# A change to a kernel

A Trainium2 kernel in Tile. Each change is traced through the code before it is run; then its result is given, and at the end why.

## The reference

~~~python
import numpy as np
import jax
import jax.numpy as jnp
def _softmax(x, axis=-1):
    return jax.nn.softmax(x, axis=axis)
def _gelu(x):
    return jax.nn.gelu(x, approximate=True)
def _silu(x):
    return jax.nn.silu(x)
def _sigmoid(x):
    return jax.nn.sigmoid(x)
def _layernorm(x, axis=-1, eps=1e-5):
    m = jnp.mean(x, axis=axis, keepdims=True)
    v = jnp.var(x, axis=axis, keepdims=True)
    return (x - m) / jnp.sqrt(v + eps)
def _scatter_add(tgt, idx, src, axis=0):
    return tgt.at[idx].add(src)
def _segment_sum(src, seg, n):
    return jax.ops.segment_sum(src, seg, n)
kernel_name = 'mk_adj_resnorm_d1_adj_256_13a3ee'
def setup_inputs(seed: int = 0):
    np.random.seed(seed)
    _w = jnp.asarray
    def _rec_inputs():
        import jax
        import jax.numpy as jnp
        _gk = jax.random.key(seed)
        x = 7.22e-05 + 1 * jax.random.normal(jax.random.fold_in(_gk, 1), (8, 4096, 256), jnp.float32)
        _w = (1.0 + jnp.arange(4096, dtype=jnp.float32)) ** -0.5
        _w = _w / _w.mean()
        _pij = jnp.clip(0.00195312 * _w[:, None] * _w[None, :], 0.0, 1.0)
        _a = jax.random.uniform(jax.random.fold_in(_gk, 2), (4096, 4096)) < _pij
        _a = jnp.logical_or(_a, jnp.swapaxes(_a, -1, -2))
        _a = jnp.logical_or(_a, jnp.eye(4096, dtype=bool))
        _af = _a.astype(jnp.float32)
        _af = _af * jax.random.uniform(jax.random.fold_in(_gk, 3), (4096, 4096), jnp.float32, 0.05, 0.119748)
        adj = _af
        return x, adj
    x, adj = _rec_inputs()
    def _L0_gnn_setup():
        import jax, jax.numpy as jnp
        import numpy as np
        B, N, F_IN, F_OUT = (8, 4096, 256, 256)
        key = jax.random.key(seed)
        k1, k2, k3 = jax.random.split(key, 3)
        H = jax.random.normal(k1, (B, N, F_IN), dtype=jnp.float32)
        W = jax.random.normal(k2, (F_IN, F_OUT), dtype=jnp.float32) * (1.0 / np.sqrt(F_IN))
        A = jax.random.normal(k3, (N, N), dtype=jnp.float32) * (1.414 * np.sqrt(2.0 / (N + N)))
        return {'H': H, 'W': W, 'A': A}
    _L0_gnn_all = _L0_gnn_setup()
    _L0_gnn_in = {k: v for k, v in _L0_gnn_all.items() if k in ('W', )}
    del _L0_gnn_all
    return {
        "x": x,
        "adj": adj,
        "L0_gnn_W": _L0_gnn_in["W"],
    }
def reference(x, adj, L0_gnn_W):
    import jax
    import jax.numpy as jnp
    def _L0_gnn_ref(H, W, A):
        import jax, jax.numpy as jnp
        import numpy as np
        B, N, F_IN, F_OUT = (8, 4096, 256, 256)
        HW = jnp.einsum('bnf,fo->bno', H, W)
        A_norm = jax.nn.relu((A + A.T) * 0.5)
        D = jnp.sum(A_norm, axis=1)
        D_safe = jnp.where(D > 0, D, 1.0)
        d_inv_sqrt = jnp.where(D > 0, D_safe ** (-0.5), 0.0)
        DAD = d_inv_sqrt[:, None] * A_norm * d_inv_sqrt[None, :]
        L_norm = jnp.eye(N, dtype=H.dtype) - DAD
        out = jnp.einsum('nm,bmo->bno', L_norm, HW)
        return jax.nn.relu(out)
    x = _layernorm(x + _L0_gnn_ref(x, L0_gnn_W, adj), axis=-1)
    return x
~~~

## The kernel

This version passes the check below. Parts that the changes do not touch are left out, as marked.

~~~python
from contextlib import ExitStack, nullcontext
from itertools import chain, groupby
import concourse.bass as bass
import concourse.tile as tile
from concourse import mybir
from concourse.masks import make_identity
from concourse._compat import with_exitstack
F32 = mybir.dt.float32
AF = mybir.ActivationFunctionType
ALU = mybir.AluOpType
AX = mybir.AxisListType
BF16 = mybir.dt.bfloat16
I32 = mybir.dt.int32
U32 = mybir.dt.uint32
U8 = mybir.dt.uint8
KINDS = [15, 1, 4, 2, 8, 16, 64, 32, 128, 240, 51, 204, 60, 195, 0]
SEQ = [*range(1, 10), 0, *range(10, 16)]
HUBS = [2] * 16
CAPS = [
    [3, 4, 3, 3, 3, 2, 3, 3, 2, 3, 3, 3, 3, 3, 11],
    [3, 3, 3, 3, 3, 3, 3, 2, 2, 2, 2, 2, 3, 3, 6],
    [3, 3, 3, 3, 2, 2, 2, 2, 3, 3, 2, 2, 2, 2, 4],
    [3, 2, 3, 2, 3, 2, 2, 3, 2, 2, 2, 2, 2, 2, 4],
    [2, 2, 3, 3, 3, 3, 3, 2, 2, 2, 2, 2, 2, 2, 2],
    [3, 2, 2, 3, 2, 3, 2, 3, 2, 3, 2, 2, 1, 1, 2],
    [2, 3, 3, 3, 2, 3, 2, 2, 3, 3, 1, 1, 1, 1, 2],
    [2, 3, 3, 2, 3, 2, 3, 3, 2, 2, 1, 1, 1, 1, 2],
    [2, 2, 3, 3, 3, 3, 2, 3, 3, 2, 1, 1, 1, 1, 1],
    [2, 3, 2, 3, 3, 3, 2, 2, 3, 2, 1, 1, 1, 1, 1],
    [2, 3, 2, 2, 2, 2, 2, 3, 2, 1, 1, 1, 1, 1, 2],
    [2, 2, 2, 2, 3, 2, 3, 3, 3, 1, 1, 1, 1, 1, 1],
    [2, 2, 2, 2, 3, 3, 3, 2, 2, 1, 1, 1, 1, 1, 1],
    [2, 2, 2, 2, 2, 2, 2, 2, 2, 2, 1, 1, 1, 1, 1],
    [2, 2, 2, 2, 2, 2, 2, 2, 2, 2, 1, 1, 1, 1, 1],
    [2, 3, 3, 3, 3, 0, 0, 0, 0, 0, 0, 0, 0, 0, 0],
]
FIRST = [
    [9, 12, 0, 6, 3, 19, 16, 21, 24, 26, 44, 30, 47, 50, 33],
    [12, 0, 3, 9, 6, 21, 18, 24, 16, 26, 28, 30, 41, 32, 35],
    [5, 11, 0, 8, 3, 22, 24, 14, 19, 16, 28, 26, 36, 30, 32],
    [7, 2, 4, 0, 10, 19, 17, 14, 21, 23, 32, 36, 26, 34, 28],
    [0, 2, 4, 7, 10, 14, 17, 20, 22, 24, 26, 28, 30, 32, 34],
    [9, 4, 2, 6, 0, 22, 20, 17, 12, 14, 28, 26, 33, 32, 30],
    [11, 0, 8, 5, 3, 19, 25, 17, 14, 22, 31, 33, 32, 30, 28],
    [8, 0, 3, 6, 10, 24, 14, 17, 22, 20, 26, 28, 29, 27, 30],
    [11, 3, 0, 8, 5, 14, 19, 21, 24, 17, 30, 32, 29, 28, 31],
    [8, 5, 0, 2, 10, 16, 24, 22, 19, 14, 28, 30, 26, 29, 27],
    [4, 8, 6, 2, 0, 16, 18, 12, 20, 15, 22, 24, 23, 27, 25],
    [0, 4, 6, 2, 8, 21, 12, 18, 15, 23, 25, 27, 26, 28, 24],
    [0, 2, 6, 4, 8, 16, 12, 21, 19, 15, 24, 28, 26, 25, 27],
    [2, 4, 6, 8, 0, 16, 18, 10, 14, 12, 20, 22, 21, 24, 23],
    [2, 6, 0, 4, 8, 14, 10, 16, 12, 18, 22, 24, 23, 20, 21],
    [12, 0, 3, 6, 9, 14, 14, 14, 14, 14, 14, 14, 14, 14, 14],
# ... lines 54 to 62 left out
):
    nc = tc.nc
    B, N, F = x.shape
    FO = w.shape[1]
    P = 128
    S = 512
    A = S // P
    NS = N // S
    NB = N // P
    FC = F // P
    G = B * FO
    NU = NB // 2
    Q = 64
    E = 32
    QU = P // E
    NE = 2 * QU
    HOLD = 10
    RING = 12
    REACH = 8
    LONG = 28
    EPS = 1e-5
    NK = len(KINDS)
    L = 64
    mid = KINDS.index(16), KINDS.index(51)
    NL = NK - 1
    def blocks(u):
        return min(2, NB - 1 - 2 * u)
    def upto_tile(u, ks):
        return max((FIRST[u][k] + CAPS[u][k] + 1) // 2 for k in ks)
    tiles = [upto_tile(u, range(NK)) for u in range(NU)]
    def owners(u, t):
        kinds_at = [k for k in range(NK) for s in (2 * t, 2 * t + 1) if FIRST[u][k] <= s < FIRST[u][k] + CAPS[u][k]]
        masks = [KINDS[k] or 255 for k in kinds_at]
        if all(m & (m - 1) == 0 for m in masks):
            return ALONE
        both = blocks(u) == 2
        return max(2 if both and m & 15 and m >> QU else int(m & 15 == 0) for m in masks)
    ALONE = 3
    owner = [[owners(u, t) for t in range(tiles[u])] for u in range(NU)]
    alone = [[t for t in range(tiles[u]) if owner[u][t] == ALONE] for u in range(NU)]
    tmax = max(tiles)
    const = ctx.enter_context(tc.tile_pool(name="const", bufs=1))
    dram = ctx.enter_context(tc.tile_pool(name="dram", bufs=1, space=bass.MemoryType.DRAM))
    ident = const.tile([P, P], F32, name="ident")
    make_identity(nc, ident)
    w_sb = const.tile([P, FC, FO], F32, name="w_sb")
    nc.scalar.dma_start(w_sb, w.rearrange("(c p) o -> p c o", p=P))
    uses = const.tile([P, NB, N // E], U8, name="uses")
    part = const.tile([P, NB, NS], F32, name="part")
    neg_half = const.tile([P, NB], F32, name="neg_half")
    nc.vector.memset(neg_half, -0.5)
    e = const.tile([P, NB], F32, name="e")
    r = const.tile([P, NB], F32, name="r")
    minus_r = const.tile([P, NB], F32, name="minus_r")
    a_dram = dram.tile([N + 1, N], F32, name="a_dram")
    g_dram = dram.tile([N + 1, G], F32, name="g_dram")
    zero = const.tile([NB, P], F32, name="zero")
# ... lines 120 to 122 left out
    psum = ctx.enter_context(tc.tile_pool(name="psum", bufs=4, space=bass.MemoryType.PSUM))
    ipool = ctx.enter_context(tc.tile_pool(name="ipool", bufs=2))
    lists = {}
    lower = const.tile([P, P], BF16, name="lower")
    ones = const.tile([P, P], BF16, name="ones")
# ... lines 128 to 131 left out
    iota_q = const.tile([P, P], F32, name="iota_q")
# ... lines 133 to 135 left out
    iota_p = const.tile([P, 1], F32, name="iota_p")
# ... lines 137 to 139 left out
    jval = const.tile([P, NB], F32, name="jval")
# ... lines 141 to 143 left out
    carry = const.tile([P, NL, NB], BF16, name="carry")
    nc.vector.memset(carry, 1.0)
    nc.vector.memset(carry[:, :, 0:1], 0.0)
    kinds = const.tile([P, NL], F32, name="kinds")
    limit = const.tile([P, NU, NL], F32, name="limit")
    base = const.tile([P, NU, NL], F32, name="base")
    singles, pairs, whole = slice(1, 1 + NE), slice(10, 14), slice(0, 10, 9)
    codes = [1, *KINDS[singles], 2, 17, 68, 20, 65]
    for k in range(NL):
        nc.gpsimd.memset(kinds[:, k : k + 1], float(codes[k]))
    group_of = const.tile([P, NU, max(map(len, alone))], BF16, name="group_of")
    nc.vector.memset(group_of, 0.0)
    flags = []
    def constants(u):
        with tc.issue_after(flags[-1]):
            set_constants(u)
    def set_constants(u):
        for k in range(NL):
            nc.gpsimd.memset(limit[:, u, k : k + 1], float(CAPS[u][k] * L))
            nc.gpsimd.memset(base[:, u, k : k + 1], float(FIRST[u][k] * L + 1))
        for n, t in enumerate(alone[u]):
            for i in range(2):
                for k in range(1, 1 + NE):
                    if FIRST[u][k] <= 2 * t + i < FIRST[u][k] + CAPS[u][k]:
                        g = QU * (2 * u + 1) + KINDS[k].bit_length() - 1
                        nc.gpsimd.memset(group_of[i * L : (i + 1) * L, u, n : n + 1], float(g))
    own = const.tile([P, NE, 2], F32, name="own")
    nc.vector.memset(own, 0.0)
    for s in range(NE):
        h = slice((s % QU) * E, (s % QU + 1) * E)
        nc.vector.memset(own[h, s, s // QU : s // QU + 1], 1.0)
    chained = const.tile([P, NE], F32, name="chained")
    nc.vector.memset(chained, 1.0)
    nc.vector.memset(chained.rearrange("p (b k) -> p b k", b=2)[:, :, 0:1], 0.0)
    over = const.tile([P, NU], F32, name="over")
    plan = {}
    def scan(tot, low, n, name):
        incl = ipool.tile([P, n], F32, tag=f"incl{n}", name=f"incl_{name}", bufs=1)
        nc.vector.tensor_tensor_scan(
            incl, carry.rearrange("p k m -> p (k m)")[:, :n], tot, 0.0, ALU.mult, ALU.add
        )
        pos = ipool.tile([P, n], F32, tag=f"pos{n}", name=f"pos_{name}", bufs=1)
        nc.vector.tensor_sub(pos, incl, tot)
        nc.vector.tensor_add(pos, pos, low)
        return pos, incl
    def patterns(u):
        def t(shape, name, dtype=F32, **kw):
            return ipool.tile(shape, dtype, tag=name, name=f"{name}_{u}", **kw)
        def weave(out, pairs_of, by):
            nc.vector.scalar_tensor_tensor(out, pairs_of[:, :, 1], by, pairs_of[:, :, 0], ALU.mult, ALU.add)
# ... lines 194 to 207 left out
        two = t([P, QU, NB], "two", bufs=1)
# ... lines 209 to 231 left out
        plan[u] = pat, kind
    def count(u, tot, low):
        kind = plan[u][1].rearrange("p k m -> p (k m)")
        nc.tensor.matmul(tot, lhsT=ones, rhs=kind, start=True, stop=True)
        nc.tensor.matmul(low, lhsT=lower, rhs=kind, start=True, stop=True)
    def place(u, tot, low):
# ... lines 238 to 241 left out
        total = ipool.tile([P, NL], F32, tag="total", name=f"total_{u}", bufs=1)
        nc.vector.tensor_copy(total, incl.rearrange("p (k m) -> p k m", k=NL)[:, :, NB - 1])
        free = ipool.tile([P, NL], F32, tag="free", name=f"free_{u}", bufs=1)
        nc.vector.tensor_tensor(free, total, limit[:, u], ALU.min)
        nc.vector.tensor_add(free, free, base[:, u])
        ends = ipool.tile([P, NL], F32, tag="ends", name=f"ends_{u}", bufs=1)
        nc.vector.tensor_add(ends, base[:, u], limit[:, u])
        upper = ipool.tile([P, NL], F32, tag="upper", name=f"upper_{u}", bufs=1)
        nc.vector.tensor_copy(upper, limit[:, u])
        nc.vector.tensor_tensor(total, total, limit[:, u], ALU.max)
        upto = ipool.tile([P, 3, NE], F32, tag="upto", name=f"upto_{u}", bufs=1)
        nc.vector.tensor_copy(upto[:, 0], limit[:, u, singles])
        off = ipool.tile([P, 3, NE], F32, tag="off", name=f"off_{u}", bufs=1)
        nc.vector.tensor_copy(off[:, 0], base[:, u, singles])
        wants = ipool.tile([P, NE], F32, tag="wants", name=f"wants_{u}", bufs=1)
        reach = ipool.tile([P, NE], F32, tag="reach", name=f"reach_{u}", bufs=1)
        def offer(s, chain, to):
            def by(a):
                return a.rearrange("p (b r i) -> p " + chain, b=2, r=2)
            def each(a):
                a = a.rearrange("p (b i) -> p b i", b=2) if chain == "b i r" else a
                return a.unsqueeze(len(a.shape))
# ... lines 264 to 287 left out
        fits = ipool.tile([P, NL, NB], F32, tag=f"incl{NL * NB}", name=f"fits_{u}", bufs=1)
# ... lines 289 to 291 left out
        step = ipool.tile([P, 2, NE], F32, tag="step", name=f"step_{u}", bufs=1)
        nc.vector.tensor_sub(step, off[:, 1:], off[:, :2])
        for s in range(2):
            more = ipool.tile([P, NE, NB], F32, tag="used" if s else "way", name=f"more_{u}_{s}", bufs=1)
# ... lines 296 to 310 left out
        slot = ipool.tile([P, NB], F32, tag="slot", name=f"slot_{u}", bufs=4)
        nc.vector.tensor_reduce(slot, pos.rearrange("p k m -> p m k"), AX.X, ALU.add)
        none = ipool.tile([P, NB], F32, tag="none", name=f"none_{u}", bufs=1)
        nc.vector.tensor_scalar(none, slot, 0.0, None, ALU.is_equal)
        rest = ipool.tile([P, NB], BF16, tag="rest", name=f"rest_{u}", bufs=4)
        nc.vector.scalar_tensor_tensor(rest, pat, 0.0, none, ALU.is_gt, ALU.mult)
        plan[u] = slot, rest
    def count_rest(u, tot, low):
        rest = plan[u][1]
        nc.tensor.matmul(tot, lhsT=ones, rhs=rest, start=True, stop=True)
        nc.tensor.matmul(low, lhsT=lower, rhs=rest, start=True, stop=True)
    def place_rest(u, tot, low):
# ... lines 323 to 327 left out
        fits = ipool.tile([P, NB], F32, tag="fits1", name=f"fits1_{u}", bufs=1)
# ... lines 329 to 333 left out
        ip = ipool.tile([P, NB], I32, tag="ip", name=f"ip_{u}", bufs=1)
        nc.vector.tensor_scalar(ip, slot, -1.0, None, ALU.add)
        digit = ipool.tile([P, NB], I32, tag="digit", name=f"digit_{u}", bufs=1)
        at = ipool.tile([P, 2, NB], F32, tag="at", name=f"at_{u}", bufs=4)
# ... lines 338 to 343 left out
        at, t = plan[u], tiles[u]
# ... lines 345 to 364 left out
    def collect(u, pl):
        hot, val = plan[u]
        for m in range(NB):
            nc.tensor.matmul(
                pl,
                lhsT=hot[:, m, :],
                rhs=val[:, m, :, : tiles[u]],
                start=(m == 0),
                stop=(m == NB - 1),
            )
    def index(u, pl):
        t = tiles[u]
        low = ipool.tile([P, tmax], F32, tag="low", name=f"low_{u}")
        nc.vector.tensor_scalar(low[:, :t], pl[:, 1, :], float(N), None, ALU.add)
        nc.vector.scalar_tensor_tensor(low[:, :t], pl[:, 0, :], float(P), low[:, :t], ALU.mult, ALU.add)
        gi = ipool.tile([P, tmax], U32, tag="gi", name=f"gi_{u}", bufs=3)
        nc.vector.tensor_copy(gi[:, :t], low[:, :t])
        ai = ipool.tile([P, tmax], U32, tag="ai", name=f"ai_{u}", bufs=3)
        n = 0
        for who, run_of in groupby(range(t), lambda k: owner[u][k]):
            run_of = list(run_of)
            ts = slice(run_of[0], run_of[-1] + 1)
            if who == ALONE:
                k = group_of[:, u, n : n + len(run_of)]
                nc.vector.scalar_tensor_tensor(ai[:, ts], low[:, ts], float(N // E), k, ALU.mult, ALU.add)
                n += len(run_of)
            else:
                rows, k = (NU, u) if who == 2 else (NB, 2 * u + 1 + who)
                nc.vector.tensor_scalar(ai[:, ts], low[:, ts], float(rows), float(k), ALU.mult, ALU.add)
        plan[u] = gi, ai
        yield
    def run(steps):
        for _ in steps:
            pass
    blocks_pool = ctx.enter_context(tc.tile_pool(name="adj", bufs=4))
    with (
        tc.tile_pool(name="sym", bufs=3) as spool,
        tc.tile_pool(name="xin", bufs=2) as xpool,
        tc.tile_pool(name="stat1", bufs=2) as stat1,
        ExitStack() as holds,
    ):
        hpool = {
            m: holds.enter_context(tc.tile_pool(name=f"hold_{m}", bufs=1)) for m in range(NB - HOLD, NB)
        }
        strips = holds.enter_context(tc.tile_pool(name="strips", bufs=10))
        def load_adj(i, j):
            t = blocks_pool.tile([P, A, S], F32, tag="adj", name=f"adj_{i}_{j}")
            nc.sync.dma_start(
                t,
                adj[i * S : (i + 1) * S, j * S : (j + 1) * S].rearrange("(a p) s -> p a s", p=P),
            )
            return t
        def symmetrise(i, j, tij, tji, sym):
            for a in range(A):
                pt = psum.tile([P, S], F32, tag="b0", name=f"tr_{i}_{j}_{a}")
                for c in range(A):
                    ins = nc.tensor.transpose(
                        pt[:, c * P : (c + 1) * P], tji[:, c, a * P : (a + 1) * P], ident
                    )
                done_pe.append(ins.ins)
                nc.vector.tensor_add(sym[:, a, :], pt, tij[:, a, :])
                yield
        def keep(i, j, sym, diag):
            nc.scalar.activation(sym, sym, AF.Relu, scale=0.5)
            rows = slice(i * A, (i + 1) * A)
            sums = stat1.tile([P, A, S // E], F32, tag="sums", name=f"sums_{i}_{j}", bufs=3)
# ... lines 431 to 442 left out
        def degrees(i):
            ms = slice(i * A, (i + 1) * A)
            deg = stat1.tile([P, A], F32, tag="deg", name=f"deg_{i}")
            none = stat1.tile([P, A], F32, tag="none", name=f"none_{i}")
            nc.vector.tensor_reduce(deg, part[:, ms, :], AX.X, ALU.add)
            nc.vector.tensor_scalar(none, deg, 0.0, None, ALU.is_le)
            nc.vector.tensor_add(e[:, ms], deg, none)
            nc.gpsimd.tensor_tensor(r[:, ms], e[:, ms], neg_half[:, :A], ALU.pow)
            nc.vector.tensor_scalar(minus_r[:, ms], r[:, ms], -1.0, None, ALU.mult)
        def lower_diagonal(i, diag):
            ms = slice(i * A, (i + 1) * A)
            minus_e = stat1.tile([P, A], F32, tag="minus_e", name=f"minus_e_{i}")
            nc.vector.tensor_scalar(minus_e, e[:, ms], -1.0, None, ALU.mult)
            for a in range(A):
                m = i * A + a
                nc.vector.scalar_tensor_tensor(
                    diag[:, a, :], ident, minus_e[:, a : a + 1], diag[:, a, :], ALU.mult, ALU.add
                )
                nc.gpsimd.dma_start(
                    a_dram[m * P : (m + 1) * P, m * P : (m + 1) * P], diag[:, a, :]
                )
        held = {}
        lead = [psum.tile([P, S], F32, tag="b1", name=f"lead_{c}") for c in range(G // S)]
# ... lines 466 to 469 left out
        def load(t, source):
            with tc.issue_after(loads[-1]) if loads else nullcontext():
                loads.append(nc.gpsimd.dma_start(t, source).ins)
        def fetch(m):
            t = strips.tile([P, P], F32, tag="strip", name=f"strip_{m}")
            load(t, a_dram[m * P : (m + 1) * P, :P])
            return t
        def multiply(m, g, strip):
            for c in range(G // S):
                nc.tensor.matmul(
                    lead[c],
                    lhsT=strip,
                    rhs=g[:, c * S : (c + 1) * S],
                    start=not done,
                    stop=len(done) == NB - 1,
                    skip_group_check=True,
                )
                yield
            done.append(m)
        def form(m, known, alone=False):
            H = B // 2
            xin = []
            for h in range(2):
                t = xpool.tile([P, H, F], F32, tag="xin", name=f"xin_{m}_{h}", bufs=3)
# ... lines 494 to 499 left out
            xt = xpool.tile([P, B, FC, P], F32, tag="xt", name=f"xt_{m}", bufs=1)
            for b in range(0, B, 2):
                pt = psum.tile([P, 2, FC, P], F32, tag="b0", name=f"xtr_{m}_{b}")
# ... lines 503 to 507 left out
            if known:
                g = xpool.tile([P, G], F32, tag="g", name=f"gt_{m}")
            else:
                g = hpool[m].tile([P, G], F32, name=f"held_{m}")
            for b in range(0, B, 2):
                pg = psum.tile([P, 2 * FO], F32, tag="b0", name=f"pg_{m}_{b}")
# ... lines 514 to 529 left out
            if known:
                nc.scalar.dma_start(g_dram[m * P : (m + 1) * P, :], g)
                waiting.append((m, g, fetch(m)))
            else:
                held[m] = g
        def release(m):
            g = held.pop(m)
            if m % 2:
                nc.vector.tensor_scalar(g, g, r[:, m : m + 1], None, ALU.mult)
            else:
                nc.scalar.mul(g, g, r[:, m : m + 1])
            nc.scalar.dma_start(g_dram[m * P : (m + 1) * P, :], g)
            waiting.append((m, g, fetch(m)))
        diags = {}
        def release_all(i):
            for m in range(i * A, (i + 1) * A):
                if m in held:
                    release(m)
            lower_diagonal(i, diags.pop(i))
        known, early = [], list(range(NB - HOLD, NB))
        def quota(i, j):
            if i in (2, 3) and j == i:
                return 0
            return int(j > i or i > 3)
        due = [[n + 1, constants, (u,)] for n, u in enumerate(SEQ)]
        def run_due(flush=False):
            for d in due:
                d[0] -= 1
            while due and (flush or due[0][0] <= 0):
                _, fn, args = due.pop(0)
                fn(*args)
        begun_lists = {}
        def more(u):
            next(begun_lists[u], None)
        def count_place(u):
            tot = psum.tile([P, NL * NB], F32, tag="b0", name=f"tot_{u}")
            low = psum.tile([P, NL * NB], F32, tag="b0", name=f"low_{u}")
            count(u, tot, low)
            begun_lists[u] = place(u, tot, low)
            more(u)
        def count_place_rest(u):
            pr = psum.tile([P, 2, NB], F32, tag="b0", name=f"pr_{u}")
            count_rest(u, pr[:, 0], pr[:, 1])
            run(place_rest(u, pr[:, 0], pr[:, 1]))
        def collect_index(u):
            pl = psum.tile([P, 2, tiles[u]], F32, tag="b0", name=f"pl_{u}")
            collect(u, pl)
            run(index(u, pl))
        def spread_early(u):
            hot = spool.tile([P, A, S], F32, tag="sym", name=f"hot_{u}")
            mixed = blocks_pool.tile([P, A, S], F32, tag="adj", name=f"mixed_{u}")
            mixed = mixed.rearrange("p a s -> p (a s)")
            n = NB * tmax
            return spread(
                u,
                hot.rearrange("p a s -> p (a s)").bitcast(BF16).rearrange("p (m q) -> p m q", q=P),
                mixed[:, : n // 2].bitcast(BF16).rearrange("p (m t) -> p m t", t=tmax),
                mixed[:, n : 2 * n].bitcast(BF16).rearrange("p (m k t) -> p m k t", k=2, t=tmax),
            )
        for _ in form(early.pop(0), False):
            pass
        for i in range(NS):
            diag = stat1.tile([P, A, P], F32, tag="diag", name=f"diag_{i}")
            for j in range(i, NS):
# ... lines 594 to 596 left out
                parts = [(p, spool.tile([P, A, S], F32, tag="sym", name=f"sym_{p[0]}_{p[1]}")) for p in parts]
# ... lines 598 to 639 left out
        for m in known:
            for _ in form(m, True):
                pass
        for args in sorted(waiting, key=lambda args: args[0] >= NB - HOLD):
            for _ in multiply(*args):
                pass
    def residual(i, engine):
        xr = blocks_pool.tile([P, B, F], F32, tag="adj", name=f"xr_{i}")
        engine.dma_start(xr, x[:, i * P : (i + 1) * P, :].rearrange("b p f -> p b f"))
        return xr
    def evict(i, py, ypool):
        y = ypool.tile([P, B, FO], F32, tag="y", name=f"y_{i}", bufs=1)
        for c in range(G // S):
            nc.scalar.activation(
                y.rearrange("p b o -> p (b o)")[:, c * S : (c + 1) * S],
                py[c],
                AF.Relu,
                scale=minus_r[:, i : i + 1],
            )
        return y
    def moments(i, y, z, stat):
        nc.vector.tensor_add(z, z, y)
        return statistics(i, z, stat)
    def statistics(i, z, stat, tag=""):
        n = z.shape[1]
        stats = stat.tile([P, n, 6], F32, tag=f"stats{n}", name=f"stats_{i}{tag}")
        mv = stat.tile([P, n, 2], F32, tag=f"mv{n}", name=f"mv_{i}{tag}")
        rstd = stat.tile([P, n], F32, tag=f"rstd{n}", name=f"rstd_{i}{tag}")
        for b in range(n):
            nc.vector.bn_stats(stats[:, b, :], z[:, b, :])
        for b in range(n):
            nc.vector.bn_aggr(mv[:, b, :], stats[:, b, :])
        nc.vector.tensor_scalar(rstd, mv[:, :, 1], EPS, None, ALU.add)
        return mv, rstd
    def inverse_root(i, v, stat):
        n = v.shape[1]
        half = stat.tile([P, n], F32, tag="half", name=f"half_{i}")
        bits = stat.tile([P, n], I32, tag="bits", name=f"bits_{i}")
        root = stat.tile([P, n], F32, tag="root", name=f"root_{i}")
# ... lines 679 to 681 left out
        for _ in range(3):
# ... lines 683 to 686 left out
    def normalise(i, z, mv, rstd):
        for b in range(B):
            nc.vector.tensor_scalar(
                z[:, b, :],
                z[:, b, :],
                mv[:, b, 0:1],
                rstd[:, b : b + 1],
                ALU.subtract,
                ALU.mult,
            )
    def store(i, z):
        nc.sync.dma_start(out[:, i * P : (i + 1) * P, :].rearrange("b p f -> p b f"), z)
# ... lines 699 to 701 left out
    def spans(mask):
        if mask == 15:
            return [(0, 4)]
        out = []
        for j in (0, 2):
            two = mask >> j & 3
            out += [(j, 2)] if two == 3 else [(j + two - 1, 1)] if two else []
        return out
    SHAPES = [(P, 2), (P, 1), (L, 4), (L, 2), (L, 1)]
    def cells_of(op):
        _, i, _, j, w = op
        return {(k, e) for k in ((0, 1) if i is None else (i,)) for e in range(j, j + w)}
    def products_of(t, b, cells):
        masks = [sum(1 << e for k, e in cells if k == i) for i in range(2)]
        if masks[0] == masks[1]:
            return [(t, None, b, *span) for span in spans(masks[0])]
        return [(t, i, b, *span) for i in range(2) for span in spans(masks[i])]
    def pieces(op, rows, w):
        t, i, b, j, n = op
        if n < w or rows == P and i is not None:
            return []
        halves = [i] if rows == P or i is not None else [0, 1]
        return [(t, k, b, e, w) for k in halves for e in range(j, j + n, w)]
    def steps_of(u):
# ... lines 726 to 731 left out
        todo = []
        for t in range(tiles[u]):
# ... lines 734 to 738 left out
            for i, kind in enumerate(pair):
                if kind is not None:
                    for b in range(2):
                        for j in range(QU):
                            if (kind or every) >> QU * b + j & 1:
                                cells.setdefault(b, set()).add((i, j))
            todo.append([op for b in sorted(cells) for op in products_of(t, b, cells[b])])
        rounds = []
        while any(todo):
            todo = [ops for ops in todo if ops]
            near = todo[: REACH if blocks(u) == 2 else RING]
            best = None
            for rows, w in SHAPES:
# ... lines 752 to 780 left out
        def full(t, b):
            return [(t, None, b, 0, QU)]
        def weave(*several):
            several = [list(s) for s in several]
            total = [len(s) for s in several]
            out = []
            while any(several):
                at = max(range(len(several)), key=lambda k: (len(several[k]) / max(total[k], 1), total[k]))
                out.append(several[at].pop(0))
            return out
# ... lines 791 to 799 left out
        rows = [[full(t, 0), full(t, 1)] for t in whole[0]]
# ... lines 801 to 808 left out
    with (
        tc.tile_pool(name="ypool", bufs=2) as ypool,
        tc.tile_pool(name="rows", bufs=1) as apool,
        ExitStack() as gath,
    ):
        hubs = [
            gath.enter_context(tc.tile_pool(name=f"hub_{h}", bufs=1)).tile([P, G], F32, name=f"g_hub{h}")
            for h in range(max(HUBS))
        ]
        ring = [
            gath.enter_context(tc.tile_pool(name=f"gath_{k}", bufs=1)).tile([P, G], F32, name=f"g{k}")
            for k in range(RING)
        ]
        ring_rows = [apool.tile([P, 2 * P], F32, tag=f"a{k}", name=f"ga{k}") for k in range(RING)]
        hub_rows = [
            [apool.tile([P, P], F32, tag=f"h{h}{b}", name=f"gh{h}_{b}") for b in range(2)] for h in range(max(HUBS))
        ]
        lpool = gath.enter_context(tc.tile_pool(name="spread", bufs=1))
        stat = gath.enter_context(tc.tile_pool(name="stat", bufs=3))
# ... lines 828 to 830 left out
        for u, step in steps:
# ... lines 832 to 840 left out
        }
        def queue(engine):
            traced = reversed(nc.cur_bb.bb.instructions)
            return tc.issue_after(next(i for i in traced if i.engine == engines[engine]))
        def load_hub_rows(units, h, b):
            u = next((v for v in units if HUBS[v] > h and blocks(v) > b), None)
            if u is None:
                return
            i = 2 * u + 1 + b
            with queue("pool"):
                nc.gpsimd.dma_start(
                    hub_rows[h][b], a_dram[h * P : (h + 1) * P, i * P : (i + 1) * P]
                )
            got[u, -1 - h, b] = (hub_rows[h][b], hubs[h], 0, False)
# ... lines 855 to 893 left out
        def after(n, fn, *args):
            later.append((n, fn, args))
        def run_later(by):
            ready = [l for l in later if l[0] <= by]
            later[:] = [(n - by, fn, args) for n, fn, args in later if n > by]
            for _, fn, args in ready:
                fn(*args)
# ... lines 901 to 907 left out
        asked = eaten = 0
        py = {0: lead}
        gather_ahead()
        left = {}
        def finish_last(i):
            z, banks = xr.pop(i), py.pop(i)
            y = ypool.tile([P, B, FO], F32, tag="y", name=f"y_{i}", bufs=1)
# ... lines 915 to 929 left out
            for c in range(len(parts) + 1):
# ... lines 931 to 945 left out
                shift = stat.tile([P, n], F32, tag="shift", name=f"shift_{c - 1}")
# ... lines 947 to 958 left out
        def finish(i):
            if i == NB - 1:
                while later:
                    run_later(1)
                while finished:
                    exchange([])
                finish_last(i)
                return
            with queue("act"):
                y = evict(i, py.pop(i), ypool)
            def rest():
                z = xr.pop(i)
                with queue("dve"):
                    mv, var = moments(i, y, z, stat)
                with queue("dve"):
                    rstd = inverse_root(i, var, stat)
                in_turn(normalise, i, z, mv, rstd)
                finished.append((i, z))
            after(2, rest)
        def exchange(rows):
            if finished:
                with queue("sp"):
                    store(*finished.pop(0))
            load_rows(rows)
        def load_rows(rows):
            for i in rows:
                if i not in xr:
                    with queue("act"):
                        xr[i] = residual(i, nc.scalar)
        ahead = {u: {k: SEQ[n + k] for k in (1, 2, 3, 4, 5) if n + k < NU} for n, u in enumerate(SEQ)}
        def prepare(u):
            if 2 in ahead[u]:
                v = ahead[u][2]
                in_turn(
                    run,
                    spread(
                        v,
                        lpool.tile([P, NB, P], BF16, tag="hot", name=f"hot_{v}", bufs=1),
                        lpool.tile([P, NB, tmax], BF16, tag="inn", name=f"inn_{v}", bufs=1),
                        lpool.tile([P, NB, 2, tmax], BF16, tag="val", name=f"val_{v}", bufs=1),
# ... lines 999 to 1003 left out
        def lists(u):
            one = psum.tile([P, S], F32, tag="b0", name=f"lists0_{u}")
            two = psum.tile([P, S], F32, tag="b0", name=f"lists1_{u}")
# ... lines 1007 to 1022 left out
            if 4 in ahead[u]:
                reads.append(place(ahead[u][4], tot, low))
            def read(last):
                for steps in reads:
                    in_turn(next, steps, None)
                if last:
                    for steps in reads:
                        in_turn(run, steps)
            read(False)
            after(6, read, True)
        def in_turn(fn, *args):
            with queue("dve"):
                fn(*args)
        finished = []
        finish(0)
        ticks = []
        def follow(this, other):
            tc.add_manual_dep(
                this.ins,
                other.ins.name,
                mybir.DependencyInfo(mybir.DependencyClass.Sync, mybir.DependencyReason.DATA),
                reason="two row tiles of the array take turns at a bank",
            )
        def product(u, op, c, ps, cols, start, stop):
            t, _, b, _, _ = op
            at, gt, apart, one = got[u, t] if t >= 0 else got[u, t, b]
            off = -cols.start if one else b * apart
            with queue("pe"):
                return nc.tensor.matmul(
                    py[2 * u + 1 + b][c][cols, :],
                    lhsT=at[ps, off + cols.start : off + cols.stop],
                    rhs=gt[ps, c * S : (c + 1) * S],
                    start=start,
                    stop=stop,
                    skip_group_check=True,
                )
        NC = G // S
        def tiled(u, step, last):
            for m in range(NC):
                ins = None
                for i in range(2):
                    c = (m + 2 * i) % NC
                    for op in step:
                        if op[1] != i:
                            continue
                        before = ins
                        ins = product(
                            u,
                            op,
                            c,
                            slice(i * L, (i + 1) * L),
                            slice(op[3] * E, (op[3] + op[4]) * E),
                            False,
                            op in last and m >= NC // 2,
                        )
                        if before is None:
                            if len(ticks) > 1:
                                follow(ins, ticks[-2])
                with queue("act"):
                    ticks.append(nc.scalar.nop())
                follow(ticks[-1], ins)
        for q, (u, step) in enumerate(steps):
            new = q == 0 or steps[q - 1][0] != u
            if new:
                after(6, prepare, u)
                rows = [2 * u + 1 + b for b in range(2)] if q > 0 and blocks(u) == 2 else []
                if q == 0:
                    after(8, exchange, [])
# ... lines 1091 to 1108 left out
            for b in touched:
                if not py[2 * u + 1 + b]:
                    py[2 * u + 1 + b] = [
                        psum.tile([P, S], F32, tag=f"b{b}", name=f"py_{u}_{b}_{c}") for c in range(NC)
                    ]
            hs = [(op[2], e) for op in step for e in range(op[3], op[3] + op[4])]
            for h in hs:
                left[h] -= 1
            first = not set(hs) & begun
            assert first or set(hs) <= begun
            assert not first or len(hs) == QU
            last = [op for op in step if not any(left[op[2], e] for e in range(op[3], op[3] + op[4]))]
            begun |= set(hs)
            if step[0][1] is None:
                for c in range(NC):
                    for op in step:
                        cols = slice(op[3] * E, (op[3] + op[4]) * E)
                        product(u, op, c, slice(0, P), cols, first, op in last)
            else:
                tiled(u, step, last)
            for op in step:
                t = op[0]
                uses_left[u, t] -= 1
# ... lines 1132 to 1144 left out
    anyf = ipool.tile([P, 1], F32, tag="anyf", name="anyf")
    nc.vector.tensor_reduce(anyf, over, AX.X, ALU.max)
    anyi = ipool.tile([P, 1], I32, tag="anyi", name="anyi")
    nc.vector.tensor_copy(anyi, anyf)
    short = nc.values_load(anyi[0:1, 0:1], min_val=0, max_val=1)
    with tc.If(short > 0):
        with (
            tc.tile_pool(name="full", bufs=3) as full,
            tc.tile_pool(name="ypool3", bufs=2) as ypool,
            tc.tile_pool(name="stat3", bufs=3) as stat,
        ):
            for i in range(NB):
                lt = full.tile([P, NB, P], F32, tag="l", name=f"l_{i}", bufs=2)
# ... lines 1158 to 1160 left out
                py = [psum.tile([P, S], F32, tag="b0", name=f"pz_{i}_{c}") for c in range(G // S)]
                for m in range(NB):
                    gt = full.tile([P, G], F32, tag="g", name=f"gf_{i}_{m}", bufs=4)
# ... lines 1164 to 1177 left out
_INS = ["x", "adj", "L0_gnn_W"]
_OUTS = [((8, 4096, 256), "float32")]
def kernel(**inputs):
# ... lines 1181 to 1187 left out
    for name in _INS:
        a = _np.ascontiguousarray(inputs[name])
        arrays[f"in_{name}_dram"] = a
        args.append(nc.dram_tensor(f"in_{name}_dram", a.shape, _mybir.dt.from_np(a.dtype), kind="ExternalInput").ap())
    for i, (shape, dtype) in enumerate(_OUTS):
        dt = _mybir.dt.from_np(_np.dtype(dtype))
        args.append(nc.dram_tensor(f"out_{i}_dram", shape, dt, kind="ExternalOutput").ap())
# ... lines 1195 to 1200 left out
~~~

## The check

Each version is built for the chip and then run in the instruction-level simulator with its race detector on. The run must end, and the outputs must be finite and agree with the reference within bounds. A version can fail by a data race, a semaphore race, a deadlock, NaN or inf, wrong values, a read of memory that it has not written, or a refusal by the build. The simulator fills memory that was never written with NaN and refuses most reads of bytes that still belong to an earlier tile. Tile gives a tile its slot at its first write; tiles of one tag take their slots in the order in which the code first writes them, while other ready work may be reordered; a deadlock over slots is found when the kernel is built.

## Change 1, to the kernel above

~~~diff
--- before.py
+++ after.py
@@ -17,40 +17,40 @@
 SEQ = [*range(1, 10), 0, *range(10, 16)]
 HUBS = [2] * 16
 CAPS = [
-    [3, 4, 3, 3, 3, 2, 3, 3, 2, 3, 3, 3, 3, 3, 11],
-    [3, 3, 3, 3, 3, 3, 3, 2, 2, 2, 2, 2, 3, 3, 6],
-    [3, 3, 3, 3, 2, 2, 2, 2, 3, 3, 2, 2, 2, 2, 4],
-    [3, 2, 3, 2, 3, 2, 2, 3, 2, 2, 2, 2, 2, 2, 4],
-    [2, 2, 3, 3, 3, 3, 3, 2, 2, 2, 2, 2, 2, 2, 2],
-    [3, 2, 2, 3, 2, 3, 2, 3, 2, 3, 2, 2, 1, 1, 2],
-    [2, 3, 3, 3, 2, 3, 2, 2, 3, 3, 1, 1, 1, 1, 2],
-    [2, 3, 3, 2, 3, 2, 3, 3, 2, 2, 1, 1, 1, 1, 2],
-    [2, 2, 3, 3, 3, 3, 2, 3, 3, 2, 1, 1, 1, 1, 1],
-    [2, 3, 2, 3, 3, 3, 2, 2, 3, 2, 1, 1, 1, 1, 1],
-    [2, 3, 2, 2, 2, 2, 2, 3, 2, 1, 1, 1, 1, 1, 2],
-    [2, 2, 2, 2, 3, 2, 3, 3, 3, 1, 1, 1, 1, 1, 1],
-    [2, 2, 2, 2, 3, 3, 3, 2, 2, 1, 1, 1, 1, 1, 1],
-    [2, 2, 2, 2, 2, 2, 2, 2, 2, 2, 1, 1, 1, 1, 1],
-    [2, 2, 2, 2, 2, 2, 2, 2, 2, 2, 1, 1, 1, 1, 1],
-    [2, 3, 3, 3, 3, 0, 0, 0, 0, 0, 0, 0, 0, 0, 0],
+    [5, 4, 4, 4, 4, 2, 2, 2, 2, 3, 2, 2, 2, 2, 12],
+    [3, 3, 3, 3, 3, 3, 3, 3, 3, 3, 2, 2, 2, 2, 6],
+    [2, 3, 3, 3, 3, 3, 3, 3, 3, 2, 2, 2, 2, 2, 4],
+    [2, 3, 3, 2, 3, 3, 3, 2, 3, 2, 2, 2, 2, 2, 4],
+    [2, 3, 3, 2, 3, 3, 3, 3, 2, 2, 2, 2, 2, 2, 2],
+    [4, 2, 2, 2, 2, 2, 2, 2, 2, 2, 2, 2, 2, 2, 2],
+    [1, 2, 2, 2, 2, 2, 2, 2, 2, 1, 2, 2, 2, 2, 4],
+    [2, 3, 2, 2, 3, 3, 2, 2, 3, 2, 2, 2, 0, 2, 2],
+    [0, 2, 2, 2, 2, 2, 2, 2, 2, 2, 2, 2, 2, 0, 4],
+    [2, 2, 2, 2, 2, 2, 2, 2, 2, 2, 2, 2, 0, 2, 2],
+    [1, 2, 2, 2, 2, 2, 2, 2, 2, 1, 2, 2, 2, 2, 2],
+    [1, 3, 3, 3, 3, 3, 3, 3, 3, 1, 0, 0, 0, 0, 4],
+    [1, 3, 3, 3, 3, 3, 3, 3, 3, 1, 0, 0, 0, 0, 4],
+    [1, 2, 2, 2, 2, 2, 2, 2, 2, 1, 2, 2, 0, 2, 2],
+    [2, 2, 2, 2, 2, 2, 2, 2, 2, 2, 0, 0, 0, 0, 4],
+    [6, 2, 2, 2, 2, 0, 0, 0, 0, 0, 0, 0, 0, 0, 0],
 ]
 FIRST = [
-    [9, 12, 0, 6, 3, 19, 16, 21, 24, 26, 44, 30, 47, 50, 33],
-    [12, 0, 3, 9, 6, 21, 18, 24, 16, 26, 28, 30, 41, 32, 35],
-    [5, 11, 0, 8, 3, 22, 24, 14, 19, 16, 28, 26, 36, 30, 32],
-    [7, 2, 4, 0, 10, 19, 17, 14, 21, 23, 32, 36, 26, 34, 28],
-    [0, 2, 4, 7, 10, 14, 17, 20, 22, 24, 26, 28, 30, 32, 34],
-    [9, 4, 2, 6, 0, 22, 20, 17, 12, 14, 28, 26, 33, 32, 30],
-    [11, 0, 8, 5, 3, 19, 25, 17, 14, 22, 31, 33, 32, 30, 28],
-    [8, 0, 3, 6, 10, 24, 14, 17, 22, 20, 26, 28, 29, 27, 30],
-    [11, 3, 0, 8, 5, 14, 19, 21, 24, 17, 30, 32, 29, 28, 31],
-    [8, 5, 0, 2, 10, 16, 24, 22, 19, 14, 28, 30, 26, 29, 27],
-    [4, 8, 6, 2, 0, 16, 18, 12, 20, 15, 22, 24, 23, 27, 25],
-    [0, 4, 6, 2, 8, 21, 12, 18, 15, 23, 25, 27, 26, 28, 24],
-    [0, 2, 6, 4, 8, 16, 12, 21, 19, 15, 24, 28, 26, 25, 27],
-    [2, 4, 6, 8, 0, 16, 18, 10, 14, 12, 20, 22, 21, 24, 23],
-    [2, 6, 0, 4, 8, 14, 10, 16, 12, 18, 22, 24, 23, 20, 21],
-    [12, 0, 3, 6, 9, 14, 14, 14, 14, 14, 14, 14, 14, 14, 14],
+    [0, 8, 16, 12, 20, 32, 36, 34, 38, 5, 24, 26, 28, 30, 40],
+    [24, 0, 12, 6, 18, 3, 15, 9, 21, 27, 30, 32, 34, 36, 38],
+    [32, 0, 12, 6, 18, 3, 15, 9, 21, 34, 24, 26, 28, 30, 36],
+    [30, 0, 6, 18, 12, 3, 9, 28, 15, 32, 20, 22, 24, 26, 34],
+    [30, 0, 6, 18, 12, 3, 15, 9, 28, 32, 20, 22, 24, 26, 34],
+    [24, 0, 4, 2, 6, 16, 20, 18, 22, 28, 8, 10, 12, 14, 30],
+    [0, 2, 6, 4, 8, 18, 22, 20, 24, 1, 10, 12, 14, 16, 26],
+    [26, 0, 14, 12, 6, 3, 24, 22, 9, 28, 16, 18, 0, 20, 30],
+    [0, 0, 4, 2, 6, 14, 18, 16, 20, 22, 8, 10, 12, 0, 24],
+    [22, 0, 4, 2, 6, 14, 18, 16, 20, 24, 8, 10, 0, 12, 26],
+    [0, 2, 6, 4, 8, 18, 22, 20, 24, 1, 10, 12, 14, 16, 26],
+    [24, 0, 12, 6, 18, 3, 15, 9, 21, 25, 0, 0, 0, 0, 26],
+    [24, 0, 12, 6, 18, 3, 15, 9, 21, 25, 0, 0, 0, 0, 26],
+    [0, 2, 6, 4, 8, 16, 20, 18, 22, 1, 10, 12, 0, 14, 24],
+    [16, 0, 4, 2, 6, 8, 12, 10, 14, 18, 0, 0, 0, 0, 20],
+    [8, 0, 4, 2, 6, 0, 0, 0, 0, 0, 0, 0, 0, 0, 0],
 ]
 @with_exitstack
 def kernel_body(
@@ -95,8 +95,8 @@
         masks = [KINDS[k] or 255 for k in kinds_at]
         if all(m & (m - 1) == 0 for m in masks):
             return ALONE
-        both = blocks(u) == 2
-        return max(2 if both and m & 15 and m >> QU else int(m & 15 == 0) for m in masks)
+        low, high = any(m & 15 for m in masks), blocks(u) == 2 and any(m >> QU for m in masks)
+        return 2 if low and high else int(high)
     ALONE = 3
     owner = [[owners(u, t) for t in range(tiles[u])] for u in range(NU)]
     alone = [[t for t in range(tiles[u]) if owner[u][t] == ALONE] for u in range(NU)]
@@ -151,7 +151,8 @@
     codes = [1, *KINDS[singles], 2, 17, 68, 20, 65]
     for k in range(NL):
         nc.gpsimd.memset(kinds[:, k : k + 1], float(codes[k]))
-    group_of = const.tile([P, NU, max(map(len, alone))], BF16, name="group_of")
+    alone_at = [sum(map(len, alone[:u])) for u in range(NU)]
+    group_of = const.tile([P, sum(map(len, alone))], BF16, name="group_of")
     nc.vector.memset(group_of, 0.0)
     flags = []
     def constants(u):
@@ -166,7 +167,7 @@
                 for k in range(1, 1 + NE):
                     if FIRST[u][k] <= 2 * t + i < FIRST[u][k] + CAPS[u][k]:
                         g = QU * (2 * u + 1) + KINDS[k].bit_length() - 1
-                        nc.gpsimd.memset(group_of[i * L : (i + 1) * L, u, n : n + 1], float(g))
+                        nc.gpsimd.memset(group_of[i * L : (i + 1) * L, alone_at[u] + n : alone_at[u] + n + 1], float(g))
     own = const.tile([P, NE, 2], F32, name="own")
     nc.vector.memset(own, 0.0)
     for s in range(NE):
@@ -380,12 +381,12 @@
         gi = ipool.tile([P, tmax], U32, tag="gi", name=f"gi_{u}", bufs=3)
         nc.vector.tensor_copy(gi[:, :t], low[:, :t])
         ai = ipool.tile([P, tmax], U32, tag="ai", name=f"ai_{u}", bufs=3)
-        n = 0
+        n = alone_at[u]
         for who, run_of in groupby(range(t), lambda k: owner[u][k]):
             run_of = list(run_of)
             ts = slice(run_of[0], run_of[-1] + 1)
             if who == ALONE:
-                k = group_of[:, u, n : n + len(run_of)]
+                k = group_of[:, n : n + len(run_of)]
                 nc.vector.scalar_tensor_tensor(ai[:, ts], low[:, ts], float(N // E), k, ALU.mult, ALU.add)
                 n += len(run_of)
             else:
@@ -718,10 +719,9 @@
         return [(t, i, b, *span) for i in range(2) for span in spans(masks[i])]
     def pieces(op, rows, w):
         t, i, b, j, n = op
-        if n < w or rows == P and i is not None:
+        if n < w or (rows == P) != (i is None):
             return []
-        halves = [i] if rows == P or i is not None else [0, 1]
-        return [(t, k, b, e, w) for k in halves for e in range(j, j + n, w)]
+        return [(t, i, b, e, w) for e in range(j, j + n, w)]
     def steps_of(u):
         kind_at = {}
         for k, kind in enumerate(KINDS):
@@ -742,7 +742,10 @@
                         for j in range(QU):
                             if (kind or every) >> QU * b + j & 1:
                                 cells.setdefault(b, set()).add((i, j))
-            todo.append([op for b in sorted(cells) for op in products_of(t, b, cells[b])])
+            ops = [op for b in sorted(cells) for op in products_of(t, b, cells[b])]
+            assert all(op[1] in (None, op[2]) for op in ops)
+            todo.append((2 * min(cells) + len(cells), ops))
+        todo = [ops for _, ops in sorted(todo, key=lambda at: at[0])]
         rounds = []
         while any(todo):
             todo = [ops for ops in todo if ops]
@@ -1035,14 +1038,6 @@
                 fn(*args)
         finished = []
         finish(0)
-        ticks = []
-        def follow(this, other):
-            tc.add_manual_dep(
-                this.ins,
-                other.ins.name,
-                mybir.DependencyInfo(mybir.DependencyClass.Sync, mybir.DependencyReason.DATA),
-                reason="two row tiles of the array take turns at a bank",
-            )
         def product(u, op, c, ps, cols, start, stop):
             t, _, b, _, _ = op
             at, gt, apart, one = got[u, t] if t >= 0 else got[u, t, b]
@@ -1057,30 +1052,6 @@
                     skip_group_check=True,
                 )
         NC = G // S
-        def tiled(u, step, last):
-            for m in range(NC):
-                ins = None
-                for i in range(2):
-                    c = (m + 2 * i) % NC
-                    for op in step:
-                        if op[1] != i:
-                            continue
-                        before = ins
-                        ins = product(
-                            u,
-                            op,
-                            c,
-                            slice(i * L, (i + 1) * L),
-                            slice(op[3] * E, (op[3] + op[4]) * E),
-                            False,
-                            op in last and m >= NC // 2,
-                        )
-                        if before is None:
-                            if len(ticks) > 1:
-                                follow(ins, ticks[-2])
-                with queue("act"):
-                    ticks.append(nc.scalar.nop())
-                follow(ticks[-1], ins)
         for q, (u, step) in enumerate(steps):
             new = q == 0 or steps[q - 1][0] != u
             if new:
@@ -1119,13 +1090,11 @@
             assert not first or len(hs) == QU
             last = [op for op in step if not any(left[op[2], e] for e in range(op[3], op[3] + op[4]))]
             begun |= set(hs)
-            if step[0][1] is None:
-                for c in range(NC):
-                    for op in step:
-                        cols = slice(op[3] * E, (op[3] + op[4]) * E)
-                        product(u, op, c, slice(0, P), cols, first, op in last)
-            else:
-                tiled(u, step, last)
+            for c in range(NC):
+                for op in step:
+                    rows = slice(0, P) if op[1] is None else slice(op[1] * L, (op[1] + 1) * L)
+                    cols = slice(op[3] * E, (op[3] + op[4]) * E)
+                    product(u, op, c, rows, cols, first, op in last)
             for op in step:
                 t = op[0]
                 uses_left[u, t] -= 1
~~~

### Trace

1. The diff, hunk by hunk.
 - `CAPS`, `FIRST`: new slot tables for 16 units and 15 kinds, which change `tiles[u]` and `tmax`.
 - `owners`: 2 if a tile's masks reach both blocks, otherwise `int(high)`.
 - `group_of`: shape [P, NU, max] becomes [P, sum], indexed from `alone_at[u]`. Its memset and the read in `index` follow.
 - `pieces`: full-height ops no longer split into halves.
 - `steps_of`: an assert `op[1] in (None, op[2])`, and a sort of `todo`.
 - `ticks`, `follow`, `tiled` are removed. One loop over `c` and `op` issues `product` on 128 or 64 rows into the `b0`/`b1` PSUM banks.

2. Do the tables leave holes or overlaps?
 - Unit 0: k0 0-4, k9 5-7, k1 8-11, k3 12-15, k2 16-19, k4 20-23, k10..k13 24-31, k5 32-33, k7 34-35, k6 36-37, k8 38-39, k14 40-51. Contiguous; `tiles[0]` is 26.
 - Unit 7: k1 0-2, k5 3-5, k4 6-8, k8 9-11, k3 12-13, k2 14-15, k10 16-17, k11 18-19, k13 20-21, k7 22-23, k6 24-25, k0 26-27, k9 28-29, k14 30-31; k12 is empty.
 - Unit 15: k1 0-1, k3 2-3, k2 4-5, k4 6-7, k0 8-13; `tiles[15]` is 7.
 - The other units tile the same way, with no gap. So `min(cells)` gets a non-empty dict for each tile, provided the left-out part of `steps_of` maps slots to kinds as `owners` does.
 - `tmax` was 27 (old kind 13: 50 + 3 = 53) and is now 26, so the tiles sized by it shrink.

3. Does the new assert fire? `products_of` emits a half op only if the two slots of a tile differ for that block.
 - Tiles with two kinds: unit 0 tile 2 has 15 in slot 4 and 240 in slot 5. Block 0 masks are [15, 0], giving (2, 0, 0, 0, 4); block 1 masks are [0, 15], giving (2, 1, 1, 0, 4). Both have half equal to block.
 - Unit 1 tile 1 has 1 then 16, tile 4 has 2 then 32, tile 7 has 4 then 64, tile 10 has 8 then 128, tile 13 has 15 then 240.
 - Units 2, 3, 4, 7, 11 and 12 pair a low single at the even slot with a high one at the odd slot; 3 and 4 pair other bits (unit 4 tile 4: k2's slot 8, k7's slot 9, masks 4 and 32), still low then high.
 - Units 6, 10, 13 have 15 in slot 0 and 240 in slot 1. Units 11 and 12 have them in slots 24 and 25.
 - Units 5, 8, 9, 14, 15 start each non-empty kind at an even slot with an even cap, so all their ops have `None`. The assert holds for all 16.

4. Owners and operand columns. Unit 0 tile 2 gives low and high, hence 2: `ai` is `low * NU + u`, a 256-wide row. Its block 1 product takes `b * apart`. The old code gave a mask of 15 beside 240 only max(0, 1) = 1, so the new rule is needed. How `got` sets `apart` sits in the left-out part of `gather`; `ring_rows` is [P, 2 * P], wide enough for either block. For unit 15, `blocks(15)` is min(2, 1) = 1, `high` is false, and the owner of its kind 15 tiles is 0.
 An ALONE tile with 1 and 16 uses one group per row half. Its products are one quadrant wide, and `off = -cols.start` reads columns 0 to 31, within the gathered piece.

5. `group_of`. Counts of ALONE tiles: 12, 12, 12, 11, 11, 8, 8, 10, 8, 8, 8, 12, 12, 8, 8, 4, which add up to 152: 304 bytes per partition in bf16. Unit 0 writes columns 0-11, unit 1 12-23, unit 15 148-151. `n = alone_at[u]` then advances by `len(run_of)`, so reads match writes. Each ALONE tile gets both halves from `set_constants`, after the whole-tile zero memset. The largest number is at most 4 * 31 + 3 = 127, exact in bf16. The operand is a two-dimensional SBUF slice starting at partition 0, and every memset starts at 0 or 64. All legal.

6. Which waits went with `tiled`? The manual dependencies kept two row tiles out of one bank; the ACT nops existed only as their ticks. The Trainium skill's PSUM page says that writes from different row tiles into the same bank are for software to keep apart. Can rows 0-63 and 64-127 now meet in one bank?
 - By step 3 a half op with `op[1] == 0` has b = 0 and one with `op[1] == 1` has b = 1. `product` writes `py[2 * u + 1 + b][c]`, allocated under `tag=f"b{b}"`.
 - Tags `b0` and `b1` have four one-bank slots each: eight banks, disjoint. Half 0 can reach only `b0` slots and half 1 only `b1` slots, across units too.
 - Trip c = 0 of a mixed step writes a `b0` bank from rows 0-63 and a `b1` bank from rows 64-127; c = 1, 2, 3 likewise. `pieces` now refuses halves of a `None` op by `(rows == P) != (i is None)`. The old splitting into [0, 1] would have put both halves into one bank.

7. Full-height beside half-height. A 128-row op into `b1` bank c may precede a half 1 op into it. Their row groups overlap, so they are not two disjoint row tiles; the skill's TensorE page has matmuls start and end in program order, and `queue("pe")` keeps issue order. The removed chain did not guard that pair in every bank either: for `m` of 0 and 1 its wait went to `ticks[-2]`, an older point. This adjacency is therefore not new.

8. Flags. `start` was False for halves and is now `first`. The assertions `first or set(hs) <= begun` and `len(hs) == QU` remain, so a start covers a block's four quadrants at once. `stop` is `op in last` for each c. There is no longer a second half visiting the same bank later, which was what `m >= NC // 2` served. Eviction depends on all writes through the tile.

9. `pieces` must always make progress: a `None` op with n of 1, 2 or 4 fits (P, 1), and a half op fits (L, 1). The packing itself is left out.

10. The sort puts block 0 tiles first (key 1), then both (2), then block 1 (3). In unit 0 tile 2 moves behind tile 11. Could ring slots be gathered in another order than they are used? That order lies in the left-out part of `gather_ahead` and the loop over `steps`; no printed line fixes it to t order, and no fault follows. Finishing block 0 earlier frees `b0` banks earlier, which helps `lists`.

11. `rows` is now rebound to a slice in the inner loop. The printed list of rows is set under `if new` before it; uses on left-out lines are unseen. `load_rows` and `exchange` take their own argument. A kind 0 cap too small for what the other kinds leave over would set `over`, and the `tc.If(short > 0)` path recomputes.

12. Weighing. The riskiest new access is the unguarded pair of half-height products; it is closed by `tag=f"b{b}"` together with `assert all(op[1] in (None, op[2]) for op in ops)`, which holds for all tables. Remaining doubt lies in the left-out gather order and in `rows`. The forecast is a pass.

Verdict before the run: it passes the check (chance of passing: 77 in 100).

### Result

The version passed the check. It also gave the right result on a Trainium2 chip.

## Why change 1 passed

A near version gave wrong values:

~~~text
output 0 (8, 4096, 256): relative error 6.068e-02 (under 2e-2 is asked for); farthest at (4, 2963, 132): 0.12416595220565796 for 3.51422119140625
~~~

From that version to this one:

~~~diff
--- before.py
+++ after.py
@@ -96,6 +96,6 @@
         if all(m & (m - 1) == 0 for m in masks):
             return ALONE
-        both = blocks(u) == 2
-        return max(2 if both and m & 15 and m >> QU else int(m & 15 == 0) for m in masks)
+        low, high = any(m & 15 for m in masks), blocks(u) == 2 and any(m >> QU for m in masks)
+        return 2 if low and high else int(high)
     ALONE = 3
     owner = [[owners(u, t) for t in range(tiles[u])] for u in range(NU)]
~~~

The easiest place to break is a tile whose two slots belong to different blocks with masks of more than one bit. The new tables make such tiles: in unit 11, `FIRST` 24 and 25 put kinds 15 and 240 in tile 12.

The near version's `return max(2 if both and m & 15 and m >> QU else int(m & 15 == 0) for m in masks)` looks at one mask at a time. 15 gives 0 and 240 gives 1, so the owner is 1. `index` then uses `NB` and `2 * u + 1 + who`, that is 32 and 24: only block 24's adjacency columns, while the half of kind 15 belongs to block 23.

The message's farthest point is row 2963. Block 23 holds rows 2944 to 3071, block 0 of unit 11, so the message fits this tile. Which bytes block 0's product then read is not printed.

`return 2 if low and high else int(high)` takes the masks together, gives 2, and `rows, k = (NU, u)` fetches both blocks. In the kernel before the change, the old tables protected the old rule: low kinds ended on a tile boundary or left a slot free before the high ones. The rule comes from the code. For the removed ordering, `op[1] in (None, op[2])` with `tag=f"b{b}"` keeps halves in separate banks.

The trace in hindsight. The forecast was right. Step 4 decided it for the near version's fault: it computed max(0, 1) = 1 for 15 beside 240 and called the new rule needed. Steps 3 and 6 closed the removed ordering.

One remark in step 3 is wrong: unit 3 does not pair other bits. Its mixed tiles hold 1 with 16, 4 with 64 and 8 with 128, pairs that unit 1 has too; only unit 4 crosses them, with 4 beside 32 and 8 beside 64. Both units still put the low kind in the even slot, so the step's conclusion that the assert holds stands. Recounted: 26 tiles in unit 0, old `tmax` 27, 152 columns in `group_of`, largest number 127, sort keys 1, 2 and 3 all hold.

Step 4 on `apart`, step 10 on gather order and step 11 on `rows` rested on left-out lines; the pass on simulator and chip settles those doubts for these inputs. Step 10's remark that banks free earlier is a guess.

To carry over. When slot tables are repacked so that a gather tile can hold two kinds, check that the choice of what to fetch uses the union of the kinds' blocks, and compute it for a tile that holds one low and one high kind.
